# A change to a kernel

A Trainium2 kernel in raw Bass. Each change is traced through the code before it is run; then its result is given, and at the end why.

## The inputs

The reference program's inputs, by name, type and shape:

~~~text
L0_attn_x: float32 [4, 512, 128]
L0_attn_w_qkv: float32 [384, 128]
L0_attn_w_o: float32 [128, 128]
L0_ffn_Wqkv: float32 [6, 128, 3072]
L0_ffn_q_scale: float32 [6, 64]
L0_ffn_k_scale: float32 [6, 64]
L0_ffn_Wo: float32 [6, 1024, 128]
L0_ffn_ln_g: float32 [6, 128]
L0_ffn_ln_b: float32 [6, 128]
L0_ffn_W1: float32 [6, 128, 682]
L0_ffn_b1: float32 [6, 682]
L0_ffn_W2: float32 [6, 341, 128]
L0_ffn_b2: float32 [6, 128]
~~~

## The kernel

This version passes the check below. Parts that the changes do not touch are left out, as marked.

~~~python
from contextlib import ExitStack
import concourse.bass as bass
import numpy as np
from concourse import mybir
F32 = mybir.dt.float32
BF16 = mybir.dt.bfloat16
F32R = mybir.dt.float32r
ALU = mybir.AluOpType
ACT = mybir.ActivationFunctionType
AX_X = mybir.AxisListType.X
P = 128
SEQS, SEQ = 4, 512
TPS = SEQ // P
DEPTH = 6
PASSES = 2
HEADS, DH = 16, 64
INNER = HEADS * DH
HALF = INNER // 2
UH = HEADS // 2
PAIRS = UH // 2
WIN = 32
WPT = P // WIN
KEYS = 2 * WIN
HID = int(P * 4 * 2 / 3)
CHUNKS = [(c, min(P, HID - c)) for c in range(0, HID, P)]
NCH = len(CHUNKS)
UPS = 2 * TPS
# ... lines 28 to 34 stand in the diff
ONE, DMA_ONE = 1, 16
BLOCKS = 6
HS = SEQ // 2
MEAN_AT, VAR_AT, SPREAD_AT, NORM_AT, GATED_AT, DOWN_AT, ADD_AT = 3, 4, 5, 6, 7, 8, 9
TAIL = UPS + 2
def rotary_base():
    half = np.arange(0, DH, 2, dtype=np.float32)
    inv_freq = (1.0 / np.float32(10000.0) ** (half / np.float32(DH))).astype(np.float32)
# ... lines 43 to 45 left out
    base = (half + 0.4 * DH) / (1.4 * DH)
# ... lines 47 to 57 left out
def score_mask():
    ws, hp, q, first, g, key = np.meshgrid(
        np.arange(2), np.arange(2), np.arange(WIN), np.arange(2), np.arange(2), np.arange(KEYS), indexing="ij")
# ... lines 61 to 64 left out
def build(nc, x, w_qkv, w_o, Wqkv, Wo, W1, W2, scales_dram, vecs_dram, rot_dram, mask_dram, ident_dram, out):
    ctx = ExitStack()
    with ctx:
        def sb(name, shape, dt=F32):
            return ctx.enter_context(nc.sbuf_tensor(name, shape, dt))
        def sem(name):
            return ctx.enter_context(nc.semaphore(name))
        ident = sb("ident", [P, P])
# ... lines 73 to 75 left out
        minus_half = sb("minus_half", [P, UH * 2])
        mask = sb("mask", [P, 2, 2 * KEYS], BF16)
        rot_base = sb("rot_base", [P, TPS, 2, 2, DH])
        rot = [sb(f"rot{i}", [P, TPS, 2, 2, DH]) for i in range(2)]
        scales = sb("scales", [P, DEPTH, 2, DH])
        vecs = sb("vecs", [P, DEPTH, 3 + 2 * NCH])
# ... lines 82 to 88 stand in the diff
        w2 = sb("w2", [P, NCH, P])
        x0 = sb("x0", [P, SEQS, SEQ])
        xa = sb("xa", [P, SEQS, SEQ])
# ... lines 92 to 94 left out
        sq = sb("sq", [P, 2 * UH, DH])
        rotated = sb("rotated", [P, 4, 2, UH, DH])
# ... lines 97 to 101 left out
        ss = [sb(f"ss{h}", [P, 2 * UH]) for h in range(2)]
        ss_raw = sb("ss_raw", [P, 2 * UH])
        ss_log = sb("ss_log", [P, 2 * UH])
        guess = [sb(f"guess{h}", [P, 2 * UH]) for h in range(2)]
        three = sb("three", [P, 2 * UH])
        residue = sb("residue", [P, 2 * UH])
# ... lines 108 to 122 stand in the diff
        fn_hi = sb("fn_hi", [P, SEQ], F32R)
        fn_lo = sb("fn_lo", [P, SEQ], F32R)
        var = sb("var", [P, TPS])
# ... lines 126 to 136 left out
        tr0, tr1, s_ps, f_ps = (ctx.enter_context(nc.psum_tensor(n, [P, 512], F32)) for n in ("tr0", "tr1", "s_ps", "f_ps"))
        o_ps = ctx.enter_context(nc.psum_tensor("o_ps", [P, 2, 512], F32))
# ... lines 139 to 143 left out
        zeros_ready = sem("zeros_ready")
# ... lines 145 to 148 left out
        wo_in = sem("wo_in")
# ... lines 150 to 156 left out
        w1_split = sem("w1_split")
        xs_in = sem("xs_in")
        xs_hi_ready = sem("xs_hi_ready")
        xs_split = sem("xs_split")
        qk_ready = sem("qk_ready")
        v_ready = sem("v_ready")
        sq_ready = sem("sq_ready")
        summed = sem("summed")
# ... lines 165 to 167 left out
        ss_ready = sem("ss_ready")
        rot_parts = sem("rot_parts")
        rot_added = sem("rot_added")
        rn_ready = sem("rn_ready")
        qkn_ready = sem("qkn_ready")
        qtp_ready = sem("qtp_ready")
        ktp_ready = sem("ktp_ready")
        qt_ready = sem("qt_ready")
        kt_ready = sem("kt_ready")
        s_ready = sem("s_ready")
        mask_ready = sem("mask_ready")
        max_ready = sem("max_ready")
        dif_ready = sem("dif_ready")
        prob_ready = sem("prob_ready")
        ptp_ready = sem("ptp_ready")
        pt_ready = sem("pt_ready")
        vn_ready = sem("vn_ready")
        vhead_in = [sem(f"vhead_in{h}") for h in range(2)]
        vs_in = [sem(f"vs_in{h}") for h in range(2)]
# ... lines 187 to 194 stand in the diff
        fs_in = sem("fs_in")
        fcen_ready = sem("fcen_ready")
        fsq_ready = sem("fsq_ready")
# ... lines 198 to 200 left out
        frstd_ready = sem("frstd_ready")
# ... lines 202 to 229 left out
        def live(p, u):
            return p * UPP <= u < (p + 1) * UPP
# ... lines 232 to 239 left out
        def layers_done(p, it):
            return max(0, it - SEQS * (p * DEPTH) - SEQS + 1) + p * SEQS * DEPTH
        block = ctx.enter_context(nc.Block())
        @block.sync
        def _(sp):
            for released in (*vs_in, *vtail_in):
                sp.sem_inc(released, DMA_ONE)
            sp.dma_start(xtok[:, :, :], x.rearrange("(n p) d -> p n d", p=P)).then_inc(x_in, 16)
            sp.dma_start(ident[:, :], ident_dram).then_inc(consts_in, 16)
            def load_block(g, b):
                k = g * BLOCKS + b
                if k >= 2:
                    sp.wait_ge(wqkv_split, k - 1)
# ... lines 253 to 259 stand in the diff
            def load_w2(g):
                sp.wait_ge(fy_ready, ONE + SEQS * g)
                for j, (c, n) in enumerate(CHUNKS):
                    sp.dma_start(w2[0:n, j, :], W2[g % DEPTH, c:c + n, :]).then_inc(w2_in, 16)
            def stage_tokens(p, it):
                if it % (SEQS * DEPTH) < SEQS:
                    sp.wait_ge(mac_ready, SEQS * 2 * p + it % SEQS + 1)
                else:
                    sp.wait_ge(xa_ready, ONE + it - SEQS + 1)
                sp.wait_ge(xs_split, ONE + it)
                s = it % SEQS
                sp.dma_start(xs[0:DH, :], xa[0:DH, s, :]).then_inc(xs_in, 16)
                sp.dma_start(xs[DH:P, 1:SEQ], xa[DH:P, s, 0:SEQ - 1]).then_inc(xs_in, 16)
            def shift_ffn(it):
                sp.wait_ge(y_added, ONE + UPS * (it + 1))
                sp.wait_ge(fcen_ready, ONE + it)
                s = it % SEQS
                sp.dma_start(fs[0:DH, :], xa[0:DH, s, :]).then_inc(fs_in, 16)
                sp.dma_start(fs[DH:P, 1:SEQ], xa[DH:P, s, 0:SEQ - 1]).then_inc(fs_in, 16)
            def shift_values(U):
                TG, h = U // 2, U % 2
                sp.wait_ge(o_ready, ONE + max(0, U - 1))
                sp.wait_ge(vtail_in[h], TG * 16 + DMA_ONE)
                sp.dma_start(vs[h][0:WIN, :, :], vtail[h][0:WIN, :, :]).then_inc(vhead_in[h], 16)
                sp.wait_ge(vn_ready, ONE + U + 1)
                sp.dma_start(vs[h][WIN:P, :, :], vn[h][0:P - WIN, :, :]).then_inc(vs_in[h], 16)
                sp.wait_ge(vhead_in[h], TG * 16 + 16)
                sp.dma_start(vtail[h][0:WIN, :, :], vn[h][P - WIN:P, :, :]).then_inc(vtail_in[h], 16)
            load_block(0, 0)
            load_block(0, 1)
            sp.dma_start(rot_base[:, :, :, :, :].rearrange("p t c a d -> p (t c a d)"), rot_dram).then_inc(consts_in, 16)
            sp.dma_start(mask[:, :, :], mask_dram).then_inc(consts_in, 16)
            sp.dma_start(scales[:, :, :, :], scales_dram.unsqueeze(0).to_broadcast([P, DEPTH, 2, DH])).then_inc(vecs_in, 16)
            sp.dma_start(vecs[:, :, :], vecs_dram).then_inc(vecs_in, 16)
            sp.dma_start(wqkv_rows[:, :], w_qkv[2 * P:3 * P, :]).then_inc(mid_w_in, 16)
            sp.dma_start(wo_rows[:, :], w_o).then_inc(mid_w_in, 16)
# ... lines 296 to 300 left out
            for p in range(PASSES):
                stage_tokens(p, p * SEQS * DEPTH)
                for n in slots(p):
# ... lines 304 to 310 left out
                    if g + 1 < PASSES * DEPTH:
# ... lines 312 to 318 left out
                        load_w2(g)
            sp.wait_ge(tokens_ready, SEQS)
            sp.dma_start(out.rearrange("(n p) d -> p n d", p=P), xtok[:, :, :]).then_inc(out_done, 16)
# ... lines 322 to 339 stand in the diff
                cols = slice(b * HALF, (b + 1) * HALF)
                nc.gpsimd.tensor_tensor(wqkv_lo[g % 2][:, cols], staging[k % 2][:, :], wqkv_hi[g % 2][:, cols], ALU.subtract
                                        ).then_inc(wqkv_split, 1)
            def split_w1(g):
                pool.wait_ge(w1_hi_ready, g + 1)
                nc.gpsimd.tensor_tensor(w1_lo[:, :], w1[:, :], w1_hi[:, :], ALU.subtract).then_inc(w1_split, 1)
            def rotary_tables(g, t):
                pool.wait_ge(rot_parts, ONE + UPL * max(0, g - 1))
                pool.wait_ge(vecs_in, 32)
                pool.wait_ge(consts_in, 48)
                nc.gpsimd.tensor_tensor(rot[g % 2][:, t, :, :, :].rearrange("p c a d -> p c (a d)"),
                                        rot_base[:, t, :, :, :].rearrange("p c a d -> p c (a d)"),
                                        scales[:, g % DEPTH, :, :].rearrange("p a d -> p (a d)").unsqueeze(1).to_broadcast([P, 2, 2 * DH]),
                                        ALU.mult).then_inc(rot_ready, 1)
            def add_rotated(U):
# ... lines 355 to 360 stand in the diff
                nc.gpsimd.tensor_tensor(residue[:, :], guess[h][:, :], guess[h][:, :], ALU.mult).then_inc(newton_step, 1)
                pool.wait_ge(newton_step, 3 * U + 1)
                nc.gpsimd.tensor_tensor(residue[:, :], residue[:, :], ss[h][:, :], ALU.mult).then_inc(newton_step, 1)
# ... lines 364 to 366 left out
                pool.wait_ge(qkn_ready, ONE + U)
                nc.gpsimd.tensor_tensor(rn[:, :], guess[h][:, :], residue[:, :], ALU.mult).then_inc(rn_ready, 1)
            def normalise(U):
                h = U % 2
                pool.wait_ge(rn_ready, ONE + U + 1)
                pool.wait_ge(rot_added, ONE + U + 1)
                folded = rot_c[h].rearrange("p a h d -> p (a h) d")
                nc.gpsimd.tensor_tensor(folded, folded, rn[:, :].unsqueeze(2).to_broadcast([P, 2 * UH, DH]), ALU.mult
                                        ).then_inc(qkn_ready, 1)
# ... lines 376 to 381 left out
            for b in range(BLOCKS):
                split_low(0, b)
            for p in range(PASSES):
# ... lines 385 to 390 stand in the diff
                    if (it := ffn_of(p, n, VAR_AT + 1)) is not None:
                        pool.wait_ge(fvar_ready, ONE + it + 1)
                        nc.gpsimd.tensor_tensor(rstd[:, :], var[:, :], minus_half[:, 0:TPS], ALU.pow).then_inc(frstd_ready, 1)
# ... lines 394 to 396 left out
                    if g + 1 < PASSES * DEPTH:
# ... lines 398 to 401 left out
                    if live(p, n + 2):
# ... lines 403 to 407 left out
        def _(act):
            for released in (sq_ready, qt_ready, kt_ready, prob_ready, pt_ready, vn_ready, ot_ready, fd_ready, fsq_ready,
                             fn_hi_ready, gate_ready, guess_ready, mask_ready):
                act.sem_inc(released, ONE)
            act.wait_ge(consts_in, 48)
            nc.scalar.activation(ident16[:, :], ident[:, :], ACT.Copy).then_inc(consts_ready, 1)
            for s in range(SEQS):
                act.wait_ge(tx_ready, s + 1)
                nc.scalar.activation(x0[:, s, :], wide[s][:, :], ACT.Copy).then_inc(x0_ready, 1)
            def macaron_squares(n):
# ... lines 418 to 420 left out
                nc.scalar.activation(mac_fd[s], wide[s][:, :], ACT.Copy).then_inc(mfd_ready, 1)
            def split_high(g, b):
                k = g * BLOCKS + b
                act.wait_ge(block_in[k % 2], 16 * (k // 2 + 1))
                act.wait_ge(v_ready, ONE + UPL * max(0, g - 1))
                nc.scalar.activation(wqkv_hi[g % 2][:, b * HALF:(b + 1) * HALF], staging[k % 2][:, :], ACT.Copy
                                     ).then_inc(wqkv_hi_ready, 1)
            def split_w1_high(g):
                act.wait_ge(w1_in, 16 * g + 16)
                act.wait_ge(gated_ps, ONE + 2 * NCH * SEQS * g)
                nc.scalar.activation(w1_hi[:, :], w1[:, :], ACT.Copy).then_inc(w1_hi_ready, 1)
            def tokens_high(it):
                act.wait_ge(xs_in, 32 * it + 32)
                act.wait_ge(v_ready, ONE + UPS * max(0, it - 1))
                nc.scalar.activation(xs_hi[it % 2][:, :], xs[:, :], ACT.Copy).then_inc(xs_hi_ready, 1)
            def squares(U):
                act.wait_ge(qk_ready, ONE + U + 1)
                act.wait_ge(summed, ONE + U)
                nc.scalar.activation(sq[:, :, :].rearrange("p a d -> p (a d)"), qk_ps[:, :, :].rearrange("p a n -> p (a n)"),
                                     ACT.Square).then_inc(sq_ready, 1)
            def first_guess(U):
                h = U % 2
                act.wait_ge(ss_ready, ONE + U + 1)
                nc.scalar.activation(ss_log[:, :], ss[h][:, :], ACT.Ln).then_inc(logs_ready, 1)
                act.wait_ge(logs_ready, U + 1)
                act.wait_ge(rn_ready, ONE + max(0, U - 1))
                nc.scalar.activation(guess[h][:, :], ss_log[:, :], ACT.Exp, scale=-0.5).then_inc(guess_ready, 1)
            def queries(U):
                act.wait_ge(qtp_ready, ONE + U + 1)
                act.wait_ge(s_ready, ONE + max(0, U - 1))
                nc.scalar.activation(qt[U % 2][:, :, :].rearrange("p a n -> p (a n)"), tr0[:, :], ACT.Copy).then_inc(qt_ready, 1)
            def keys(U):
                act.wait_ge(ktp_ready, ONE + U + 1)
                at = WIN + U // 2 % TPS * P
                nc.scalar.activation(kt[U % 2][:, :, at:at + P], tr1[:, :].rearrange("p (a n) -> p a n", a=PAIRS),
                                     ACT.Copy).then_inc(kt_ready, 1)
            def place_mask(U):
                act.wait_ge(dif_ready, ONE + U)
                nc.scalar.activation(s_ps[:, :].rearrange("p (a k) -> p a k", a=PAIRS),
                                     mask[:, min(U // 2 % TPS, 1), :].unsqueeze(1).to_broadcast([P, PAIRS, 2 * KEYS]), ACT.Copy
                                     ).then_inc(mask_ready, 1)
            def exps(U):
                act.wait_ge(dif_ready, ONE + U + 1)
                nc.scalar.activation(prob[U % 2][:, :, :], prob[U % 2][:, :, :], ACT.Exp, scale=QK_SCALE).then_inc(prob_ready, 1)
            def values(U):
                TG, h = U // 2, U % 2
                act.wait_ge(v_ready, ONE + U + 1)
# ... lines 468 to 482 stand in the diff
                nc.scalar.activation(fsq[:, :], f_ps[:, :], ACT.Square).then_inc(fsq_ready, 1)
                nc.scalar.activation(fd[:, :], f_ps[:, :], ACT.Copy).then_inc(fd_ready, 1)
            def normed_high(it):
                l = it // SEQS % DEPTH
# ... lines 487 to 489 left out
            def gates(it):
                l = it // SEQS % DEPTH
# ... lines 492 to 499 left out
                split_high(0, b)
            act.wait_ge(vecs_in, 32)
            nc.scalar.preload_act_table_set("natural_log_exp_and_others")
# ... lines 503 to 529 stand in the diff
                    if m == 8:
                        split_w1_high(g)
                    if (it := staged_for(p, n, 1)) is not None:
# ... lines 533 to 541 left out
                if p == 0:
# ... lines 543 to 545 left out
                    nc.scalar.activation(wvT[:, :], tr0[:, 0:P], ACT.Copy)
                    nc.scalar.activation(woT[:, :], tr0[:, P:2 * P], ACT.Copy).then_inc(tw_out, 1)
                    act.wait_ge(vsum_ps, 1)
                    nc.scalar.activation(vsum[:, :], tr1[:, 0:SEQS], ACT.Copy).then_inc(vsum_ready, 1)
            for s in range(SEQS):
                act.wait_ge(tx_ready, SEQS + s + 1)
                nc.scalar.activation(xtok[:, s * TPS:(s + 1) * TPS, :].rearrange("p n d -> p (n d)"), wide[s][:, :],
# ... lines 553 to 563 stand in the diff
                s = n % SEQS
                dve.wait_ge(mvarp_ready, n + 1)
                nc.vector.tensor_scalar(mac_var[:, s, :], wide[s][:, 0:TPS], EPS, None, ALU.add).then_inc(mvar_ready, 1)
            def macaron_out(n):
                s = n % SEQS
                dve.wait_ge(mrb_ready, n + 1)
                nc.vector.tensor_tensor(xa[:, s, :], mac_fd[s], wide[s][:, :], ALU.mult).then_inc(mac_ready, 1)
# ... lines 571 to 575 left out
            def tokens_low(it):
                dve.wait_ge(xs_hi_ready, it + 1)
                nc.vector.tensor_tensor(xs_lo[it % 2][:, :], xs[:, :], xs_hi[it % 2][:, :].bitcast(F32), ALU.subtract
                                        ).then_inc(xs_split, 1)
            def rotate(U):
                h, t, g = U % 2, U // 2 % TPS, U // UPL
                dve.wait_ge(sq_ready, ONE + U + 1)
                dve.wait_ge(ktp_ready, ONE + max(0, U - 1))
# ... lines 584 to 590 left out
                dve.wait_ge(rot_added, ONE + max(0, U - 1))
                for lo in (0, H2):
                    to = H2 - lo
                    last = nc.vector.tensor_tensor(rot_s[h][:, :, :, to:to + H2], src[:, :, :, lo:lo + H2], part(1, lo, H2), ALU.mult)
                last.then_inc(rot_parts, 1)
            def square_sums(U):
                h = U % 2
                dve.wait_ge(sq_ready, ONE + U + 1)
                dve.wait_ge(ss_ready, ONE + U)
                nc.vector.tensor_reduce(ss_raw[:, :], sq[:, :, :], AX_X, ALU.add).then_inc(summed, 1)
                dve.wait_ge(summed, ONE + U + 1)
                dve.wait_ge(rn_ready, ONE + max(0, U - 1))
                nc.vector.tensor_scalar(ss[h][:, :], ss_raw[:, :], SQUARE_FLOOR, None, ALU.max).then_inc(ss_ready, 1)
            def row_maxima(U):
                dve.wait_ge(s_ready, ONE + U + 1)
                nc.vector.tensor_reduce(row_max[U % 2][:, :], s_ps[:, :].rearrange("p (a k) -> p a k", k=KEYS), AX_X, ALU.max
                                        ).then_inc(max_ready, 1)
            def differences(U):
                dve.wait_ge(max_ready, ONE + U + 1)
                dve.wait_ge(ptp_ready, ONE + max(0, U - 1))
# ... lines 611 to 625 stand in the diff
                s, t = U // UPS % SEQS, U // 2 % TPS
                cols = xa[:, s, t * P:(t + 1) * P]
                nc.vector.tensor_tensor(cols, tr1[:, 0:P], cols, ALU.add).then_inc(y_added, 1)
            def variance(it):
                dve.wait_ge(fvarp_ready, ONE + it + 1)
                nc.vector.tensor_scalar(var[:, :], f_ps[:, 0:TPS], EPS, None, ALU.add).then_inc(fvar_ready, 1)
            def spread(it):
                l = it // SEQS % DEPTH
                dve.wait_ge(frb_ready, ONE + it + 1)
                nc.vector.scalar_tensor_tensor(fd[:, :], fd[:, :], vecs[:, l, 0:1], f_ps[:, :], ALU.mult, ALU.mult).then_inc(fn_ready, 1)
            def normed_low(it):
                l = it // SEQS % DEPTH
                dve.wait_ge(fn_hi_ready, ONE + it + 1)
                nc.vector.scalar_tensor_tensor(fn_lo[:, :], fd[:, :], vecs[:, l, 1:2], fn_hi[:, :].bitcast(F32), ALU.add, ALU.subtract
                                               ).then_inc(fn_split, 1)
            def hidden(it):
                l = it // SEQS % DEPTH
                for i in range(2 * NCH):
                    j, (_, m) = i // 2, CHUNKS[i // 2]
                    half = slice((i % 2) * HS, (i % 2 + 1) * HS)
                    dve.wait_ge(gate_ready, ONE + 2 * NCH * it + i + 1)
                    nc.vector.scalar_tensor_tensor(hid[j][0:m, half], gated_banks[i % 3][0:m, 0:HS], vecs[0:m, l, 3 + j:4 + j],
                                                   gate[i % 3][0:m, :], ALU.add, ALU.mult).then_inc(hid_ready, 1)
            def add_ffn(it):
                l, s = it // SEQS % DEPTH, it % SEQS
                dve.wait_ge(fy_ready, ONE + it + 1)
                nc.vector.scalar_tensor_tensor(xa[:, s, :], f_ps[:, :], vecs[:, l, 2:3], xa[:, s, :], ALU.add, ALU.add).then_inc(xa_ready, 1)
            for p in range(PASSES):
                if p == 0:
                    dve.wait_ge(x0_ready, SEQS)
# ... lines 656 to 667 stand in the diff
                        variance(it)
                    if (it := ffn_of(p, n, SPREAD_AT + 1)) is not None:
                        spread(it)
                    if (it := ffn_of(p, n, NORM_AT + 1)) is not None:
                        normed_low(it)
                    if (it := ffn_of(p, n, ADD_AT)) is not None:
# ... lines 674 to 679 stand in the diff
                    if live(p, n + 2):
                        square_sums(n + 2)
                dve.wait_ge(xa_ready, ONE + SEQS * DEPTH * (p + 1))
                for s in range(SEQS):
                    nc.vector.scalar_tensor_tensor(x0[:, s, :], xa[:, s, :], 0.5, x0[:, s, :], ALU.mult, ALU.add
                                                   ).then_inc(x0_ready, 1)
                if p == 0:
                    macaron_ln(SEQS)
                    dve.wait_ge(mac_ready, 2 * SEQS)
                    nc.vector.tensor_reduce(hsum[:, :], xa[:, :, :], AX_X, ALU.add).then_inc(hsum_ready, 1)
                    dve.wait_ge(ymid_ps, 1)
                    dve.wait_ge(x0_ready, 2 * SEQS)
                    nc.vector.tensor_tensor(x0[:, :, :], x0[:, :, :], f_ps[:, 0:SEQS].unsqueeze(2).to_broadcast([P, SEQS, SEQ]), ALU.add
                                            ).then_inc(x0_ready, SEQS)
# ... lines 694 to 700 stand in the diff
            pe.wait_ge(consts_ready, 2)
            pe.wait_ge(x_in, 16)
            for s in range(SEQS):
                for j in range(TPS):
                    last = nc.tensor.transpose(wide[s][:, j * P:(j + 1) * P], xtok[:, s * TPS + j, :], ident[:, :])
                last.then_inc(tx_ready, 1)
            def macaron_ln(n0):
# ... lines 708 to 710 left out
                for s in range(SEQS):
                    pe.wait_ge(mfd_ready, n0 + s + 1)
                    for c in range(TPS):
                        last = nc.tensor.matmul(wide[s][:, c:c + 1], mac_sq[s][:, c * P:(c + 1) * P], mean_mat[:, 0:1],
                                                start=True, stop=True)
                    last.then_inc(mvarp_ready, 1)
                for s in range(SEQS):
                    pe.wait_ge(mrstd_ready, n0 + s + 1)
                    for c in range(TPS):
                        last = nc.tensor.matmul(wide[s][:, c * P:(c + 1) * P], mac_rstd[:, s, c:c + 1].to_broadcast([P, P]),
                                                ident[:, :], start=True, stop=True)
                    last.then_inc(mrb_ready, 1)
            def project(dst, U, part):
# ... lines 724 to 726 left out
                cols = slice(part * INNER + h * HALF, part * INNER + (h + 1) * HALF)
# ... lines 728 to 730 left out
            def project_qk(U):
                pe.wait_ge(rot_parts, ONE + U)
                if U % UPS == 0:
                    pe.wait_ge(xs_split, ONE + U // UPS + 1)
# ... lines 735 to 737 left out
                project(qk_ps[:, 1, :], U, 1).then_inc(qk_ready, 1)
            def project_v(U):
                pe.wait_ge(qt_ready, ONE + U + 1)
                project(tr0[:, :], U, 2).then_inc(v_ready, 1)
            def query_heads(p, U):
# ... lines 743 to 749 stand in the diff
                    pe.wait_ge(hid_ready, ONE + 2 * NCH * it + 5)
                for a in range(PAIRS):
                    last = nc.tensor.transpose(tr0[:, a * P:(a + 1) * P],
                                               rot_c[h][:, 0, 2 * a:2 * a + 2, :].rearrange("p h d -> p (h d)"), ident[:, :])
# ... lines 754 to 764 stand in the diff
                    last = nc.tensor.transpose(tr1[:, a * P:(a + 1) * P],
                                               rot_c[h][:, 1, 2 * a:2 * a + 2, :].rearrange("p h d -> p (h d)"), ident[:, :])
                last.then_inc(ktp_ready, 1)
            def scores(U):
                h, t = U % 2, U // 2 % TPS
                if U % UPP == 0:
                    nc.tensor.matmul(s_ps[:, :], ident16[:, :], mask[:, 0, :].unsqueeze(1).to_broadcast([P, PAIRS, 2 * KEYS]),
                                     start=True, stop=False, skip_group_check=True)
                else:
                    pe.wait_ge(mask_ready, ONE + U - U // UPP)
                pe.wait_ge(kt_ready, ONE + U + 1)
                for a in range(PAIRS):
                    for gg in range(2):
                        for ws in range(2):
                            for hp in range(2):
                                w, c = 2 * gg + ws, 2 * ws + hp
                                rows = slice(hp * DH, (hp + 1) * DH)
                                at = t * P + w * WIN
                                last = nc.tensor.matmul(
                                    s_ps[c * WIN:(c + 1) * WIN, (2 * a + gg) * KEYS:(2 * a + gg + 1) * KEYS],
                                    qt[h][rows, a, w * WIN:(w + 1) * WIN], kt[h][rows, a, at:at + KEYS],
# ... lines 786 to 843 stand in the diff
                pe.wait_ge(xa_ready, ONE + it)
                nc.tensor.matmul(f_ps[:, :], centre_mat[:, :], fs[:, :], start=True, stop=True).then_inc(fcen_ready, 1)
            def variances(it):
                pe.wait_ge(fd_ready, ONE + it + 1)
                for c in range(TPS):
                    last = nc.tensor.matmul(f_ps[:, c:c + 1], fsq[:, c * P:(c + 1) * P], mean_mat[:, 0:1], start=True, stop=True)
                last.then_inc(fvarp_ready, 1)
            def spread(it):
                pe.wait_ge(frstd_ready, ONE + it + 1)
                for c in range(TPS):
                    last = nc.tensor.matmul(f_ps[:, c * P:(c + 1) * P], rstd[:, c:c + 1].to_broadcast([P, P]), ident[:, :],
                                            start=True, stop=True)
                last.then_inc(frb_ready, 1)
            def gated(p, n, it):
                pe.wait_ge(fn_split, ONE + it + 1)
                pe.wait_ge(w1_split, ONE + it // SEQS + 1)
                for i in range(2 * NCH):
# ... lines 861 to 869 stand in the diff
                        dst = gated_banks[i % 3][0:m, part * HS:(part + 1) * HS]
                        cols = slice(part * HID + c, part * HID + c + m)
                        nc.tensor.matmul(dst, w1_hi[:, cols], fn_hi[:, half], start=True, stop=False)
                        nc.tensor.matmul(dst, w1_hi[:, cols], fn_lo[:, half], start=False, stop=False)
                        last = nc.tensor.matmul(dst, w1_lo[:, cols], fn_hi[:, half], start=False, stop=True)
                    last.then_inc(gated_ps, 1)
            def down(it):
                pe.wait_ge(w2_in, 16 * NCH * (it // SEQS + 1))
                pe.wait_ge(hid_ready, ONE + 2 * NCH * (it + 1))
                for j, (c, m) in enumerate(CHUNKS):
                    last = nc.tensor.matmul(f_ps[:, :], w2[0:m, j, :], hid[j][0:m, :], start=j == 0, stop=j == NCH - 1)
                last.then_inc(fy_ready, 1)
            for p in range(PASSES):
                macaron_ln(2 * p * SEQS)
                pe.wait_ge(mac_ready, 2 * p * SEQS + SEQS)
                for n in slots(p):
                    after_gated = (it := ffn_of(p, n - 1, GATED_AT)) is not None
                    if after_gated and not live(p, n):
                        pe.wait_ge(hid_ready, ONE + 2 * NCH * (it + 1))
                    if live(p, n + 2) and after_gated:
# ... lines 890 to 906 stand in the diff
                        centre(it)
                    if (it := ffn_of(p, n, VAR_AT)) is not None:
                        variances(it)
                    if (it := ffn_of(p, n, SPREAD_AT)) is not None:
# ... lines 911 to 918 stand in the diff
                    macaron_ln(SEQS)
                    pe.wait_ge(mid_w_in, 32)
                    pe.wait_ge(mac_ready, 2 * SEQS)
                    nc.tensor.transpose(tr0[:, 0:P], wqkv_rows[:, :], ident[:, :])
                    nc.tensor.transpose(tr0[:, P:2 * P], wo_rows[:, :], ident[:, :]).then_inc(tw_ready, 1)
                    pe.wait_ge(tw_out, 1)
                    pe.wait_ge(hsum_ready, 1)
                    nc.tensor.matmul(tr1[:, 0:SEQS], wvT[:, :], hsum[:, :], start=True, stop=True).then_inc(vsum_ps, 1)
                    pe.wait_ge(vsum_ready, 1)
                    nc.tensor.matmul(f_ps[:, 0:SEQS], woT[:, :], vsum[:, :], start=True, stop=True).then_inc(ymid_ps, 1)
            for s in range(SEQS):
                pe.wait_ge(x0_ready, 3 * SEQS + s + 1)
                for j in range(TPS):
                    last = nc.tensor.transpose(wide[s][:, j * P:(j + 1) * P], x0[:, s, j * P:(j + 1) * P], ident[:, :])
                last.then_inc(tx_ready, 1)
def layer_vectors(ln_g, ln_b, b1, b2):
    out = np.zeros((P, DEPTH, 3 + 2 * NCH), np.float32)
    for i, v in enumerate((ln_g, ln_b, b2)):
        out[:, :, i] = v.T
    for part in range(2):
        for j, (c, n) in enumerate(CHUNKS):
# ... lines 940 to 946 stand in the diff
    from concourse.bass_utils import run_bass_kernel_spmd
    given = {name.removeprefix("L0_"): np.asarray(a) for name, a in inputs.items()}
    x = given["attn_x"]
    nc = bacc.Bacc("TRN2", target_bir_lowering=False, num_devices=1)
    arrays = {
        "x_dram": x.reshape(-1, P),
# ... lines 953 to 971 left out
~~~

## The check

Each version is built for the chip and then run in the instruction-level simulator with its race detector on. The run must end, and the outputs must be finite and agree with the reference within bounds. A version can fail by a data race, a semaphore race, a deadlock, NaN or inf, wrong values, a read of memory that it has not written, or a refusal by the build. The simulator fills memory that was never written with NaN and refuses most reads of bytes that still belong to an earlier tile.

## Change 1, to the kernel above

~~~diff
--- before.py
+++ after.py
@@ -28,7 +28,6 @@
 UPL = UPS * SEQS
 UPP = UPL * DEPTH
 QK_SCALE = 8.0
-DV = DH + 1
 SQUARE_FLOOR = 1e-24
 EPS = 1e-5
 MASKED = -1e30
@@ -82,7 +81,7 @@
         staging = [sb(f"staging{i}", [P, HALF]) for i in range(2)]
         wqkv_hi = [sb(f"wqkv_hi{i}", [P, 3 * INNER], F32R) for i in range(2)]
         wqkv_lo = [sb(f"wqkv_lo{i}", [P, 3 * INNER], F32R) for i in range(2)]
-        wo = [sb(f"wo{i}", [P, 2, PAIRS // 2, 2, P]) for i in range(2)]
+        wo = [sb(f"wo{i}", [P, 2, PAIRS, P]) for i in range(2)]
         w1 = sb("w1", [P, 2 * HID])
         w1_hi = sb("w1_hi", [P, 2 * HID], F32R)
         w1_lo = sb("w1_lo", [P, 2 * HID], F32R)
@@ -108,15 +107,15 @@
         rn = sb("rn", [P, 2 * UH])
         qt = [sb(f"qt{h}", [P, PAIRS, P]) for h in range(2)]
         kt = [sb(f"kt{h}", [P, PAIRS, WIN + SEQ]) for h in range(2)]
-        vn = [sb(f"vn{h}", [P, UH, DV]) for h in range(2)]
-        vs = [sb(f"vs{h}", [P, UH, DV]) for h in range(2)]
-        vtail = [sb(f"vtail{h}", [P, UH, DV]) for h in range(2)]
+        vn = [sb(f"vn{h}", [P, UH, DH]) for h in range(2)]
+        vs = [sb(f"vs{h}", [P, UH, DH]) for h in range(2)]
+        vtail = [sb(f"vtail{h}", [P, UH, DH]) for h in range(2)]
         prob = [sb(f"prob{h}", [P, PAIRS * 2, KEYS]) for h in range(2)]
         row_max = [sb(f"row_max{h}", [P, PAIRS * 2]) for h in range(2)]
-        rden = sb("rden", [P, 2, PAIRS])
+        den = sb("den", [P, PAIRS * 2])
+        rden = [sb(f"rden{h}", [P, PAIRS * 2]) for h in range(2)]
         pt = [sb(f"pt{h}", [P, PAIRS, P]) for h in range(2)]
-        on = [sb(f"on{h}", [P, 2, PAIRS, DH]) for h in range(2)]
-        ot = [sb(f"ot{h}", [P, 2, PAIRS // 2, 2, 2, WIN]) for h in range(2)]
+        ot = [sb(f"ot{h}", [P, 2, PAIRS, KEYS]) for h in range(2)]
         fs = sb("fs", [P, SEQ])
         fd = sb("fd", [P, SEQ])
         fsq = sb("fsq", [P, SEQ])
@@ -187,8 +186,8 @@
         vtail_in = [sem(f"vtail_in{h}") for h in range(2)]
         o_ready = sem("o_ready")
         rden_ready = sem("rden_ready")
-        on_ready = sem("on_ready")
-        otp_ready = sem("otp_ready")
+        den_ready = sem("den_ready")
+        probn_ready = sem("probn_ready")
         ot_ready = sem("ot_ready")
         y_ready = sem("y_ready")
         y_added = sem("y_added")
@@ -253,7 +252,7 @@
                 sp.dma_start(staging[k % 2][:, :], Wqkv[g % DEPTH, :, b * HALF:(b + 1) * HALF]).then_inc(block_in[k % 2], 16)
             def load_wo(g):
                 sp.wait_ge(y_ready, ONE + UPL * max(0, g - 1))
-                sp.dma_start(wo[g % 2][:, :, :, :, :].rearrange("p c g b n -> p (c g b n)"), Wo[g % DEPTH, :, :]).then_inc(wo_in, 16)
+                sp.dma_start(wo[g % 2][:, :, :, :].rearrange("p h a n -> p (h a n)"), Wo[g % DEPTH, :, :]).then_inc(wo_in, 16)
             def load_w1(g):
                 sp.wait_ge(w1_split, ONE + g)
                 sp.dma_start(w1[:, :], W1[g % DEPTH, :, :]).then_inc(w1_in, 16)
@@ -322,18 +321,17 @@
             sp.wait_ge(out_done, 16)
         @block.gpsimd
         def _(pool):
-            for released in (rn_ready, rot_added, qkn_ready, w1_split, frstd_ready):
+            for released in (rn_ready, rot_added, qkn_ready, probn_ready, w1_split, frstd_ready):
                 pool.sem_inc(released, ONE)
             for h in range(2):
                 nc.gpsimd.memset(vtail[h][:, :, :], 0.0).then_inc(zeros_ready, 1)
                 nc.gpsimd.memset(kt[h][:, :, :], 0.0).then_inc(zeros_ready, 1)
-                nc.gpsimd.memset(vn[h][:, :, DH:DV], 1.0).then_inc(zeros_ready, 1)
             nc.gpsimd.memset(three[:, :], 3.0)
             nc.gpsimd.memset(mean_mat[:, :], 1.0 / P).then_inc(zeros_ready, 1)
             nc.gpsimd.memset(minus_half[:, :], -0.5).then_inc(zeros_ready, 1)
             nc.gpsimd.memset(xs[:, 0:1], 0.0).then_inc(zeros_ready, 1)
             nc.gpsimd.memset(fs[:, 0:1], 0.0).then_inc(zeros_ready, 1)
-            pool.wait_ge(zeros_ready, 10)
+            pool.wait_ge(zeros_ready, 8)
             def split_low(g, b):
                 k = g * BLOCKS + b
                 pool.wait_ge(wqkv_hi_ready, k + 1)
@@ -355,6 +353,12 @@
                 pool.wait_ge(rot_parts, ONE + U + 1)
                 h = U % 2
                 nc.gpsimd.tensor_tensor(rot_c[h], rot_c[h], rot_s[h], ALU.add).then_inc(rot_added, 1)
+            def scale_probs(U):
+                h = U % 2
+                pool.wait_ge(rden_ready, ONE + U + 1)
+                nc.gpsimd.tensor_tensor(prob[h][:, :, :], prob[h][:, :, :],
+                                        rden[h][:, :].unsqueeze(2).to_broadcast([P, 2 * PAIRS, KEYS]), ALU.mult
+                                        ).then_inc(probn_ready, 1)
             def inverse_norms(U):
                 h = U % 2
                 pool.wait_ge(guess_ready, ONE + U + 1)
@@ -385,6 +389,8 @@
                 for s in range(SEQS):
                     macaron_std(2 * p * SEQS + s)
                 for n in slots(p):
+                    if live(p, n - 1):
+                        scale_probs(n - 1)
                     if live(p, n + 1):
                         inverse_norms(n + 1)
                         normalise(n + 1)
@@ -468,15 +474,15 @@
                 act.wait_ge(vs_in[h], TG * 16 + DMA_ONE)
                 act.wait_ge(vtail_in[h], TG * 16 + DMA_ONE)
                 act.wait_ge(o_ready, ONE + max(0, U - 1))
-                nc.scalar.activation(vn[h][:, :, 0:DH], tr0[:, :].rearrange("p (h d) -> p h d", d=DH), ACT.Copy).then_inc(vn_ready, 1)
+                nc.scalar.activation(vn[h][:, :, :], tr0[:, :].rearrange("p (h d) -> p h d", d=DH), ACT.Copy).then_inc(vn_ready, 1)
             def weights_out(U):
                 act.wait_ge(ptp_ready, ONE + U + 1)
                 act.wait_ge(o_ready, ONE + max(0, U - 1))
                 nc.scalar.activation(pt[U % 2][:, :, :].rearrange("p a n -> p (a n)"), tr1[:, :], ACT.Copy).then_inc(pt_ready, 1)
             def outputs(U):
-                act.wait_ge(otp_ready, ONE + U + 1)
+                act.wait_ge(o_ready, ONE + U + 1)
                 act.wait_ge(y_ready, ONE + max(0, U - 1))
-                nc.scalar.activation(ot[U % 2][:, :, :, :, :, :].rearrange("p a b c d q -> p (a b c d q)"), tr0[:, :],
+                nc.scalar.activation(ot[U % 2][:, :, :, :].rearrange("p g a q -> p g (a q)"), o_ps[:, :, 0:PAIRS * KEYS],
                                      ACT.Copy).then_inc(ot_ready, 1)
             def centred(it):
                 act.wait_ge(fcen_ready, ONE + it + 1)
@@ -503,27 +509,26 @@
             for p in range(PASSES):
                 for s in range(SEQS):
                     macaron_squares(2 * p * SEQS + s)
-                act.wait_ge(zeros_ready, 10)
+                act.wait_ge(zeros_ready, 8)
                 tokens_high(p * SEQS * DEPTH)
                 for n in slots(p):
+                    if live(p, n - 2):
+                        outputs(n - 2)
+                    if live(p, n - 1):
+                        exps(n - 1)
                     if live(p, n):
                         queries(n)
-                    if live(p, n - 1):
-                        exps(n - 1)
+                        keys(n)
+                    if live(p, n + 1):
+                        first_guess(n + 1)
                     if live(p, n) and n % UPP:
                         place_mask(n)
-                    if live(p, n + 1):
-                        first_guess(n + 1)
-                    if live(p, n):
-                        keys(n)
                     if live(p, n + 2):
                         squares(n + 2)
                     if live(p, n):
                         values(n)
                     if live(p, n - 1):
                         weights_out(n - 1)
-                    if live(p, n - 2):
-                        outputs(n - 2)
                     g, m = layer_slot(p, n)
                     if g + 1 < PASSES * DEPTH and m >= 0 and m % 4 == 2 and m // 4 < BLOCKS:
                         split_high(g + 1, m // 4)
@@ -553,11 +558,11 @@
                                      ACT.Copy).then_inc(tokens_ready, 1)
         @block.vector
         def _(dve):
-            for released in (summed, ss_ready, rot_parts, max_ready, dif_ready, rden_ready, on_ready, y_added, xs_split,
+            for released in (summed, ss_ready, rot_parts, max_ready, dif_ready, rden_ready, y_added, xs_split,
                              fvar_ready, fn_ready, fn_split, hid_ready, xa_ready):
                 dve.sem_inc(released, ONE)
             dve.wait_ge(consts_in, 48)
-            dve.wait_ge(zeros_ready, 10)
+            dve.wait_ge(zeros_ready, 8)
             nc.vector.tensor_tensor(centre_mat[:, :], ident[:, :], mean_mat[:, :], ALU.subtract).then_inc(consts_ready, 1)
             dve.wait_ge(vecs_in, 32)
             def macaron_variance(n):
@@ -611,15 +616,14 @@
                 nc.vector.tensor_tensor(prob[U % 2][:, :, :], s_ps[:, :].rearrange("p (a k) -> p a k", k=KEYS),
                                         row_max[U % 2][:, :].unsqueeze(2).to_broadcast([P, 2 * PAIRS, KEYS]), ALU.subtract
                                         ).then_inc(dif_ready, 1)
-            def weighed():
-                return o_ps[:, :, 0:PAIRS * DV].rearrange("p g (a d) -> p g a d", d=DV)
-            def output_norm(U):
-                dve.wait_ge(o_ready, ONE + U + 1)
-                nc.vector.reciprocal(rden[:, :, :].unsqueeze(3), weighed()[:, :, :, DH:DV]).then_inc(rden_ready, 1)
-                dve.wait_ge(rden_ready, ONE + U + 1)
-                dve.wait_ge(otp_ready, ONE + max(0, U - 1))
-                nc.vector.tensor_tensor(on[U % 2][:, :, :, :], weighed()[:, :, :, 0:DH],
-                                        rden[:, :, :].unsqueeze(3).to_broadcast([P, 2, PAIRS, DH]), ALU.mult).then_inc(on_ready, 1)
+            def prob_sums(U):
+                h = U % 2
+                dve.wait_ge(prob_ready, ONE + U + 1)
+                dve.wait_ge(rden_ready, ONE + U)
+                nc.vector.tensor_reduce(den[:, :], prob[h][:, :, :], AX_X, ALU.add).then_inc(den_ready, 1)
+                dve.wait_ge(den_ready, U + 1)
+                dve.wait_ge(probn_ready, ONE + max(0, U - 1))
+                nc.vector.reciprocal(rden[h][:, :], den[:, :]).then_inc(rden_ready, 1)
             def add_output(U):
                 dve.wait_ge(y_ready, ONE + U + 1)
                 dve.wait_ge(y_added, ONE + U)
@@ -656,12 +660,10 @@
                 macaron_ln(2 * p * SEQS)
                 tokens_low(p * SEQS * DEPTH)
                 for n in slots(p):
-                    if live(p, n - 3):
-                        add_output(n - 3)
+                    if live(p, n - 1):
+                        prob_sums(n - 1)
                     if (it := ffn_of(p, n, GATED_AT + 1)) is not None:
                         hidden(it)
-                    if live(p, n - 2):
-                        output_norm(n - 2)
                     if (it := staged_for(p, n, 2)) is not None:
                         tokens_low(it)
                     if (it := ffn_of(p, n, VAR_AT + 1)) is not None:
@@ -674,6 +676,8 @@
                         add_ffn(it)
                     if live(p, n + 2):
                         rotate(n + 2)
+                    if live(p, n - 2):
+                        add_output(n - 2)
                     if live(p, n):
                         row_maxima(n)
                         differences(n)
@@ -694,7 +698,7 @@
                     dve.wait_ge(x0_ready, 3 * SEQS)
         @block.tensor
         def _(pe):
-            for released in (qk_ready, v_ready, qtp_ready, ktp_ready, s_ready, ptp_ready, o_ready, otp_ready, y_ready, fcen_ready,
+            for released in (qk_ready, v_ready, qtp_ready, ktp_ready, s_ready, ptp_ready, o_ready, y_ready, fcen_ready,
                              fvarp_ready, frb_ready, gated_ps, fy_ready):
                 pe.sem_inc(released, ONE)
             pe.wait_ge(consts_in, 48)
@@ -743,7 +747,7 @@
                 h = U % 2
                 pe.wait_ge(qkn_ready, ONE + U + 1)
                 if live(p, U - 3):
-                    pe.wait_ge(ot_ready, ONE + U - 2)
+                    pe.wait_ge(y_added, ONE + U - 2)
                 else:
                     pe.wait_ge(vn_ready, ONE + U)
                 if (it := ffn_of(p, U - 1, GATED_AT)) is not None:
@@ -754,11 +758,10 @@
                 last.then_inc(qtp_ready, 1)
             def key_heads(p, U):
                 h = U % 2
-                if live(p, U - 3):
-                    pe.wait_ge(y_added, ONE + U - 2)
+                if live(p, U - 2):
+                    pe.wait_ge(pt_ready, ONE + U - 1)
                 else:
                     pe.wait_ge(kt_ready, ONE + U)
-                    pe.wait_ge(pt_ready, ONE + max(p * UPP, U - 1))
                 if (it := ffn_of(p, U - 1, GATED_AT)) is not None:
                     pe.wait_ge(hid_ready, ONE + 2 * NCH * (it + 1))
                 for a in range(PAIRS):
@@ -786,58 +789,43 @@
                                     start=False, stop=True, skip_group_check=True)
                 last.then_inc(s_ready, 1)
             def prob_major(p, U):
-                pe.wait_ge(prob_ready, ONE + U + 1)
+                pe.wait_ge(probn_ready, ONE + U + 1)
                 if live(p, U + 1):
                     pe.wait_ge(kt_ready, ONE + U + 2)
                 else:
-                    pe.wait_ge(y_added, ONE + U - 1)
+                    pe.wait_ge(pt_ready, ONE + U)
                 for a in range(PAIRS):
                     last = nc.tensor.transpose(tr1[:, a * P:(a + 1) * P],
                                                prob[U % 2][:, 2 * a:2 * a + 2, :].rearrange("p g k -> p (g k)"), ident[:, :])
                 last.then_inc(ptp_ready, 1)
-            def out_major(p, U):
-                pe.wait_ge(on_ready, ONE + U + 1)
-                if live(p, U + 2):
-                    pe.wait_ge(vn_ready, ONE + U + 3)
-                else:
-                    pe.wait_ge(ot_ready, ONE + U)
-                for gg in range(2):
-                    for pg in range(PAIRS // 2):
-                        c = gg * (PAIRS // 2) + pg
-                        last = nc.tensor.transpose(tr0[:, c * P:(c + 1) * P],
-                                                   on[U % 2][:, gg, 2 * pg:2 * pg + 2, :].rearrange("p a d -> p (a d)"), ident[:, :])
-                last.then_inc(otp_ready, 1)
             def weigh_values(U):
                 TG, h = U // 2, U % 2
                 pe.wait_ge(pt_ready, ONE + U + 1)
                 pe.wait_ge(vs_in[h], TG * 16 + 16 + DMA_ONE)
                 pe.wait_ge(vhead_in[h], TG * 16 + 16)
-                pe.wait_ge(on_ready, ONE + U)
-                for gg in range(2):
-                    rows = slice(gg * KEYS, (gg + 1) * KEYS)
-                    for a in range(PAIRS):
-                        for ws in range(2):
-                            for hp in range(2):
-                                c = 2 * ws + hp
+                pe.wait_ge(ot_ready, ONE + U)
+                for a in range(PAIRS):
+                    for ws in range(2):
+                        for hp in range(2):
+                            for gg in range(2):
+                                c, rows = 2 * ws + hp, slice(gg * KEYS, (gg + 1) * KEYS)
+                                at = a * KEYS + ws * WIN
                                 last = nc.tensor.matmul(
-                                    o_ps[c * WIN:(c + 1) * WIN, gg, a * DV:(a + 1) * DV], pt[h][rows, a, c * WIN:(c + 1) * WIN],
-                                    (vn if ws else vs)[h][rows, 2 * a + hp, :], start=True, stop=True, skip_group_check=True)
+                                    o_ps[hp * DH:(hp + 1) * DH, gg, at:at + WIN], (vn if ws else vs)[h][rows, 2 * a + hp, :],
+                                    pt[h][rows, a, c * WIN:(c + 1) * WIN], start=True, stop=True, skip_group_check=True)
                 last.then_inc(o_ready, 1)
             def project_out(p, U):
                 h, g = U % 2, U // UPL
                 pe.wait_ge(ot_ready, ONE + U + 1)
-                if live(p, U + 1):
-                    pe.wait_ge(pt_ready, ONE + U + 2)
+                if live(p, U + 2):
+                    pe.wait_ge(vn_ready, ONE + U + 3)
                 else:
                     pe.wait_ge(y_added, ONE + U)
                 if U % UPL == 0:
                     pe.wait_ge(wo_in, 16 * (g + 1))
-                n = 0
-                for pg in range(PAIRS // 2):
-                    for hp in range(2):
-                        last = nc.tensor.matmul(tr1[:, 0:P], wo[g % 2][:, h, pg, hp, :], ot[h][:, :, pg, :, hp, :],
-                                                start=n == 0, stop=n == PAIRS - 1)
-                        n += 1
+                for a in range(PAIRS):
+                    last = nc.tensor.matmul(tr0[:, 0:P], wo[g % 2][:, h, a, :], ot[h][:, :, a, :],
+                                            start=a == 0, stop=a == PAIRS - 1)
                 last.then_inc(y_ready, 1)
             def centre(it):
                 pe.wait_ge(fs_in, 32 * it + 32)
@@ -861,9 +849,9 @@
                     c, m = CHUNKS[i // 2]
                     half = slice((i % 2) * HS, (i % 2 + 1) * HS)
                     if i == 1:
-                        pe.wait_ge(ot_ready, ONE + min(n - 1, (p + 1) * UPP))
+                        pe.wait_ge(y_added, ONE + min(n - 1, (p + 1) * UPP))
                     if i == 2:
-                        pe.wait_ge(y_added, ONE + min(n - 1, (p + 1) * UPP))
+                        pe.wait_ge(pt_ready, ONE + min(n, (p + 1) * UPP))
                     if i >= 3:
                         pe.wait_ge(hid_ready, ONE + 2 * NCH * it + i - 2)
                     for part in range(2):
@@ -890,17 +878,16 @@
                         project_qk(n + 2)
                     if live(p, n):
                         query_heads(p, n)
+                        key_heads(p, n)
                     if live(p, n + 2) and not after_gated:
                         project_qk(n + 2)
                     if live(p, n):
-                        key_heads(p, n)
                         project_v(n)
+                        scores(n)
                     if live(p, n - 1):
                         prob_major(p, n - 1)
-                    if live(p, n):
-                        scores(n)
                     if live(p, n - 2):
-                        out_major(p, n - 2)
+                        project_out(p, n - 2)
                     if live(p, n - 1):
                         weigh_values(n - 1)
                     if (it := ffn_of(p, n, MEAN_AT)) is not None:
@@ -911,8 +898,6 @@
                         spread(it)
                     if (it := ffn_of(p, n, DOWN_AT)) is not None:
                         down(it)
-                    if live(p, n - 2):
-                        project_out(p, n - 2)
                     if (it := ffn_of(p, n, GATED_AT)) is not None:
                         gated(p, n, it)
                 if p == 0:
@@ -940,7 +925,7 @@
             out[0:n, :, 3 + part * NCH + j] = b1[:, part * HID + c:part * HID + c + n].T
     return out
 def wo_rows_by_pair(w):
-    return w.reshape(DEPTH, HEADS // 4, 2, 2, DH, P).transpose(0, 2, 4, 1, 3, 5).reshape(DEPTH, P, -1)
+    return w.reshape(DEPTH, HEADS // 2, P, P).transpose(0, 2, 1, 3).reshape(DEPTH, P, -1)
 def kernel(**inputs):
     import ml_dtypes
     from concourse import bacc
~~~

### Trace

1. The hunks, in order.
   - Constants: `DV` is dropped.
   - `wo` becomes `[P, 2, PAIRS, P]`. `vn`, `vs` and `vtail` narrow to DH. `rden` becomes two buffers and `den` is new. `on` goes, and `ot` becomes `[P, 2, PAIRS, KEYS]`.
   - Semaphores: `on_ready` and `otp_ready` go; `den_ready` and `probn_ready` come.
   - `load_wo` takes the new shape.
   - Pool: the ones memsets go, the zeros count falls from 10 to 8, and `scale_probs` is added first in the slot.
   - ACT: `values` writes the whole `vn`, `outputs` reads `o_ps`, and the slot is reordered.
   - DVE: `output_norm` becomes `prob_sums`, first in the slot. `add_output` moves after `rotate`.
   - PE: waits in `query_heads`, `key_heads` and `prob_major` change. `out_major` goes. `weigh_values` swaps its operands. `project_out` writes `tr0` and moves up. Waits in `gated` change.
   - Host: `wo_rows_by_pair` takes a new layout.

2. Shapes. PAIRS=4, KEYS=64, DH=64, P=128. `wo` holds 2·4·128 = 1024 elements, as 2·2·2·128 did. `ot` holds 2·4·64 = 512, as before. `outputs` reads `o_ps[:, :, 0:256]` as (2, 256) into (g, a·q) = (2, 256). SBUF use shrinks (`on` is gone, the V buffers narrow), so no space sum is needed.

3. Zeros count. The old loop gave 3 increments for each of 2 halves plus mean_mat, minus_half, xs and fs: 6+4=10. The new loop gives 4+4=8. All three printed waits say 8. Closed.

4. `weigh_values`. The stationary operand is `vn`/`vs` rows gg·64..+64 with 64 columns. The moving operand is `pt` on the same rows with 32 columns. The output is partitions hp·64..+64, bank gg. Could different row tiles meet in one bank? Row tile gg always writes bank gg, so no. Each output block is one complete 64-key sum with `start=True`, and disjoint columns share no accumulation. In `project_out`, `ot[h][:, :, a, :]` gives columns gg·64+ws·32+q, which is token order for w = 2gg+ws. Rows hp·64+d of `wo` match the host reshape by 128-row pair. Closed.

5. Normalising before the transpose. `prob_sums(U)` waits for `prob_ready` ONE+U+1, sums into `den` and waits for `den_ready` U+1. That semaphore has no ONE release and gains 1 per unit, so the count is right. `rden[h]` is reused after `probn_ready` ONE+U-1, which is scale_probs(U-2). `prob_major` waits for `probn_ready` ONE+U+1. `den` is rewritten after `rden_ready` ONE+U. Closed.

6. `project_out` and its reader. The writer is now `nc.tensor.matmul(tr0[:, 0:P], ...)`. The reader, in lines outside every hunk, is still `nc.vector.tensor_tensor(cols, tr1[:, 0:P], cols, ALU.add).then_inc(y_added, 1)`. Nothing copies `tr0` into `tr1`. In slot 2, add_output(0) therefore adds what prob_major(1) left in `tr1`, transposed probabilities, to `xa`. The projection is never added. These bytes are written and finite, so the values are wrong: a certain fault if the run reaches the comparison.

7. Is that stray read also a race with a write? PE's next write to `tr1` is key_heads(n+1), behind query_heads(n+1), which waits for `y_added` ONE+n-1, that is add_output(n-2). prob_major(n-1) precedes project_out(n-2) on PE, where the Trainium skill states that matmuls complete in program order. In `gated`, i=1 waits for `y_added` before i=2 is issued. So the writes are ordered against it. Against ACT's `weights_out(n-1)` read of the same bank there is no order; the Trainium skill's PSUM page counts two engines' reads of one bank as a collision. Whether the detector reports two reads is open.

8. Ordinary slot n, cycle check. exps(n-1) needs differences(n-1) from the previous slot. prob_sums(n-1) needs exps(n-1). scale_probs(n-1) follows. prob_major(n-1) needs that and keys(n). project_out(n-2) needs values(n), whose `o_ready` need is weigh_values(n-2). weigh_values(n-1) needs weights_out(n-1), after values(n). rotate(n+2) needs key_heads(n) and squares(n+2). No cycle without the feed-forward work.

9. Slot n in which PE runs `gated(p, n, it)`. HID=341, NCH=3, so i runs 0..5. At i=3: `pe.wait_ge(hid_ready, ONE + 2 * NCH * it + i - 2)`, i.e. one more than the ONE+6·it reached before, so hidden(it) i=0 must be done. On DVE, hidden(it) stands in slot n+1 (`GATED_AT + 1`), now after `prob_sums(n + 1 - 1)` = prob_sums(n). That one waits for `prob_ready` ONE+n+1, given by exps(n), which ACT issues in slot n+1.

10. Where does ACT run gates(it)? The dispatch lines are left out, but the passing version bounds them. There the first ACT call of slot n+1 is queries(n+1), which needs query_heads(n+1), queued on PE behind all of gated(it). That gated needs `hid_ready`, hence `gate_ready`. So the gates needed for i=0..3 must stand on ACT no later than the end of slot n, ahead of exps(n) of slot n+1.

11. Does gates(it) let ACT go on to exps(n)? It must produce six `gate_ready` increments, since hidden waits `ONE + 2 * NCH * it + i + 1`. Gate i=3 needs the data of gated i=3; the line with its `gated_ps` wait is left out, but without such a wait the passing code would read an unwritten result. The ring is then: PE gated i=3 waits for hidden i=0; DVE waits in prob_sums(n) for exps(n); ACT waits in gates(it) i=3 for gated i=3.

12. Did the old order avoid this? Old DVE slot n+1 had only add_output(n-2) before hidden, and its project_out ran in PE slot n before `gated`. So the old code had no ring. Could n be outside `live`, so that prob_sums is skipped? Feed-forward blocks begin after the first sequence's 8 units and run among later sequences' units in a pass of 192, so n is live for the first ones.

13. Two findings stand. The wait ring is met at the first `gated` and holds on every schedule, so no output would be compared. The stale `tr1` read would give wrong values if the run ended; its read-read bank overlap could be reported as a conflict earlier. The forecast is a deadlock, with wrong values next and a bank conflict after that.

Verdict before the run: it deadlocks (chance of passing: 2 in 100).

### Result

The version failed with a data race.

~~~text
PsumBankConflict: PSUM bank conflict (core 0): DVE READ(tr1) and the earlier Activation READ(tr1) both use PSUM bank 1, partitions 0-31, and nothing orders them: the earlier instruction is Activation instruction #50 and engine DVE is only synchronized with Activation instructions through #49.
Prior Instruction I-10164 : ACT Activation wait:S[o_ready]>=1 out=[dt.float32@pt1_set:[[512, 128], [1, 512]]] in=[dt.float32@tr1_set:[[512, 128], [1, 512]], 0, 1, 0] func=ActivationFunctionType.Copy  update:S[pt_ready]++1
Current Instruction I-22608 : DVE TensorTensor wait:S[y_added]>=1 out=[dt.float32@xa_set:[[2048, 128], [1, 128]]] in=[dt.float32@tr1_set:[[512, 128], [1, 128]], dt.float32@xa_set:[[2048, 128], [1, 128]]] op=AluOpType.add  update:S[y_added]++1
~~~

## Trying a fix

Steps 6 and 7 found it: instruction #50 is `weights_out` reading `tr1` into `pt1`; the unordered DVE read is `add_output`, left on `tr1`. It must read `tr0`. Steps 9 to 11 found the hidden ring, so `hidden` must precede `prob_sums`.

~~~diff
--- before.py
+++ after.py
@@ -630,5 +630,5 @@
                 s, t = U // UPS % SEQS, U // 2 % TPS
                 cols = xa[:, s, t * P:(t + 1) * P]
-                nc.vector.tensor_tensor(cols, tr1[:, 0:P], cols, ALU.add).then_inc(y_added, 1)
+                nc.vector.tensor_tensor(cols, tr0[:, 0:P], cols, ALU.add).then_inc(y_added, 1)
             def variance(it):
                 dve.wait_ge(fvarp_ready, ONE + it + 1)
@@ -661,8 +661,8 @@
                 tokens_low(p * SEQS * DEPTH)
                 for n in slots(p):
+                    if (it := ffn_of(p, n, GATED_AT + 1)) is not None:
+                        hidden(it)
                     if live(p, n - 1):
                         prob_sums(n - 1)
-                    if (it := ffn_of(p, n, GATED_AT + 1)) is not None:
-                        hidden(it)
                     if (it := staged_for(p, n, 2)) is not None:
                         tokens_low(it)
~~~

`project_out(n-2)` writes `tr0` after `values(n)`, and `query_heads(n+1)` waits for the matching `y_added`, so the moved read is ordered on both sides. With `hidden` first, gate 3 no longer depends on a later `exps`; `hidden` itself needs only work queued earlier. No count or space changes. The remaining risk is a wait in a left-out line or a numerical slip in the new output layout, and it looks moderate to small. Chance of passing: 85 in 100.

The patched version passed the check.

The run confirms that the patched version ends with matching values; it was not run on a chip. The patch cures the stale read and keeps the new layout. It gives up `prob_sums` starting ahead of `hidden` in a slot that has both. No run tested the second hunk alone, so its need is not proven, and the ring it answers rests on left-out `gates` lines. No other printed place needs mending.

## Why change 1 failed

The case is decided by the bank rule, on which the check and the Trainium skill's PSUM page agree: two engines may not use one bank and quadrant unordered, reads against reads included.

Before the change, DVE could read `tr1` safely. `project_out` waited for `pt_ready, ONE + U + 2`, that is `weights_out(U+1)`, before it wrote `tr1`, and `add_output` followed through `y_ready`. The change put a wait for `vn_ready` in its place, which suits a result in `tr0` and says nothing of ACT's last read of `tr1`.

A chip would be harmed. An overlap can corrupt both reads, and even without one `xa` receives transposed probabilities instead of the projection.

The trace in hindsight. Step 6 found the stale read and step 7 the unordered pair, but step 7 ended: "Whether the detector reports two reads is open". The PSUM page lists reads against reads as a collision, so the check's bank rule should have been taken to cover them.

Step 13 then ranked "The wait ring is met at the first `gated`" first, without placing the two faults in time. `add_output(0)` stands in slot 2, because `live(p, n - 2)` first holds there. The ring needs `gated`, which by step 12's own words begins after the first sequence's 8 units. The simulator therefore reaches the bank conflict long before any ring could close.

Steps 9 to 12 argue the ring from the printed orders and the likely place of the left-out `gates` call. The failing version stopped before it, so no run shows it. The patched version issues `hidden(it)` ahead of `prob_sums(n - 1)`, which takes the DVE link out of that ring, and it ends. The counts in steps 3, 5 and 9 stand on recount.

To carry over. When a change moves a result to another PSUM bank, check that every reader moved with it and that the replaced waits still order any read left on the old bank against other engines' reads. When several faults are found, rank them by the slot in which each is first met.
